# A change to a kernel

A Trainium2 kernel in raw Bass. Each change is traced through the code before it is run; then its result is given, and at the end why.

## The inputs

From the reference program:

~~~python
kernel_name = 'mk_xattn_ffn_d2_seqx_r8_46f43a'
~~~

The reference program's inputs, by name, type and shape:

~~~text
x: float32 [16, 256, 128]
ctx_1024: float32 [16, 1601, 128]
itok_BxS_0_7: int32 [16, 256]
itok_BxS_0_4092: int32 [16, 256]
L0_xattn_Wqj: float32 [128, 128]
L0_xattn_Wkj: float32 [128, 128]
L0_xattn_Wvj: float32 [128, 128]
L0_xattn_Wqi: float32 [128, 128]
L0_xattn_Wki: float32 [128, 128]
L0_xattn_Wvi: float32 [128, 128]
L0_xattn_Wout: float32 [128, 128]
L0_xattn_gain: float32 []
L0_xattn_council_weights: float32 [2]
L0_ffn_Wg: float32 [8, 128]
L0_ffn_bg: float32 [8]
L0_ffn_bias: float32 [8]
L0_ffn_W1: float32 [8, 512, 128]
L0_ffn_b1: float32 [8, 512]
L0_ffn_W2: float32 [8, 128, 512]
L0_ffn_b2: float32 [8, 128]
L0_ffn_Ws1: float32 [512, 128]
L0_ffn_bs1: float32 [512]
L0_ffn_Ws2: float32 [128, 512]
L0_ffn_bs2: float32 [128]
L1_xattn_Wq: float32 [128, 128]
L1_xattn_bq: float32 [128]
L1_xattn_Wk: float32 [128, 128]
L1_xattn_bk: float32 [128]
L1_xattn_Wv: float32 [128, 128]
L1_xattn_bv: float32 [128]
L1_xattn_Wo: float32 [128, 128]
L1_xattn_bo: float32 [128]
L1_ffn_Wm: float32 [128, 128]
L1_ffn_bm: float32 [128]
L1_ffn_expert_emb: float32 [16, 16]
L1_ffn_W1: float32 [16, 16, 64]
L1_ffn_b1: float32 [16, 64]
L1_ffn_W2: float32 [16, 64, 16]
L1_ffn_b2: float32 [16, 16]
L1_ffn_Wo: float32 [128, 128]
L1_ffn_bo: float32 [128]
~~~

## The kernel

This version passes the check below. Parts that the changes do not touch are left out, as marked.

~~~python
from contextlib import ExitStack
import numpy as np
import concourse.bass as bass
from concourse import mybir
F32 = mybir.dt.float32
F32R = mybir.dt.float32r
I32 = mybir.dt.int32
ALU = mybir.AluOpType
ACT = mybir.ActivationFunctionType
AX = mybir.AxisListType.X
P = 128
BATCH, SEQ, D = 16, 256, 128
CTX = 1601
TOKENS = BATCH * SEQ
TILES = TOKENS // P
BT = 4
BLOCK = BT * P
BLOCKS = TILES // BT
# ... lines 19 to 24 left out
CH = HID0 // P
HEADS, DK = 16, 8
HG = 4
GROUPS = HEADS // HG
KT = -(-CTX // P)
CTXP = KT * P
QT = SEQ // P
# ... lines 32 to 34 left out
KCH = [(i, min(512, CTX - i)) for i in range(0, CTX, 512)]
H1, E1, HD1, I1 = 8, 16, 16, 64
PAIRS = E1 // 2
HP = H1 // 2
class Chain:
    def __init__(self, eng, sem):
        self.eng, self.sem, self.base, self.n = eng, sem, 0, 0
    def mark(self, ins):
        ins.then_inc(self.sem, 1)
        self.n += 1
        return ins
    def settle(self):
        self.eng.wait_ge(self.sem, self.base + self.n)
    def step(self, ins):
        self.mark(ins)
        self.settle()
        return ins
    def at(self, base):
        self.base, self.n = base, 0
def wait(eng, sem, value, k=0, ring=0):
    if isinstance(value, int) and value <= 0:
        return
    eng.wait_ge(sem, value)
# ... lines 58 to 63 left out
def program(nc, io, phases="ABCD"):
    with ExitStack() as top:
        x_sb = top.enter_context(nc.sbuf_tensor("x_sb", [P, TILES, D], F32))
        ident = top.enter_context(nc.sbuf_tensor("ident", [P, P], F32))
# ... lines 68 to 93 left out
class Norm:
    def __init__(self, ctx, nc, tag):
        def sb(name, shape):
            return ctx.enter_context(nc.sbuf_tensor(f"{tag}_{name}", shape, F32))
# ... lines 98 to 131 left out
def gather_attention(nc, io, x_sb, ident, x_rows, loaded):
    with ExitStack() as ctx:
        def sb(name, shape, dt=F32):
            return ctx.enter_context(nc.sbuf_tensor("A_" + name, shape, dt))
        def ps(name, shape):
            return ctx.enter_context(nc.psum_tensor("A_" + name, shape, F32))
        def sem(name):
            return ctx.enter_context(nc.semaphore("A_" + name))
# ... lines 140 to 170 left out
        ps_o = [ps(f"ps_o{i}", [P, BT, D]) for i in range(2)]
# ... lines 172 to 186 left out
        s_shifted = sem("s_shifted")
# ... lines 188 to 195 left out
        with nc.Block() as block:
            @block.sync
            def _(sp):
                sp.dma_start(ptr[:], io["pointers"]).then_inc(s_ptr, 16)
                for h in range(2):
                    half = slice(h * TILES // 2, (h + 1) * TILES // 2)
# ... lines 202 to 227 left out
            def _(dve):
# ... lines 229 to 306 left out
                top_score, total, inverse = (soft[:, i, :, :] for i in range(3))
# ... lines 308 to 320 left out
                def mixes(k, parity, last, turn):
                    wait(dve, s_ztr, 2 * k - 1)
                    chain.at(before_mix + MIX * k)
                    for w in range(WIN):
                        for i in range(BT):
                            row = window[:, bass.ds(k * BT + i, 1), w, :].rearrange("p a d -> p (a d)")
                            for q in range(2):
                                to, weight = z[:, parity, i, q, :], probs[:, q, w, bass.ds(k * BT + i, 1)]
                                if w == 0:
                                    chain.mark(V.tensor_scalar(to, row, weight, None, ALU.mult))
                                else:
                                    ins = V.scalar_tensor_tensor(to, row, weight, to, ALU.mult, ALU.add)
# ... lines 333 to 335 left out
                def add_to_stream(k, parity):
                    dve.wait_ge(s_o, k + 1)
                    to = x_sb[:, bass.ds(k * BT, BT), :]
# ... lines 339 to 408 left out
def expert_layer(nc, io, x_sb, ident):
    with ExitStack() as ctx:
        def sb(name, shape, dt=F32):
            return ctx.enter_context(nc.sbuf_tensor("B_" + name, shape, dt))
        def ps(name, shape):
            return ctx.enter_context(nc.psum_tensor("B_" + name, shape, F32))
        def sem(name):
            return ctx.enter_context(nc.semaphore("B_" + name))
        w_up = sb("w_up", [P, GROUPS0, HID0])
        w_down = sb("w_down", [P, GROUPS0, CH, D])
        b_up = sb("b_up", [P, GROUPS0 * CH])
        b_down = sb("b_down", [GROUPS0, D])
        w_gate = sb("w_gate", [P, EXPERTS0])
        b_gate = sb("b_gate", [P, 2, EXPERTS0])
        order = sb("order", [P, EXPERTS0])
# ... lines 424 to 427 left out
        left = sb("left", [P, BT, EXPERTS0])
        best = sb("best", [P, BT])
        hit = sb("hit", [P, BT, EXPERTS0])
        chosen = sb("chosen", [P, 2, BT, EXPERTS0])
        gate = sb("gate", [P, 2, BT, GROUPS0])
        gate_t = sb("gate_t", [GROUPS0, 2, BLOCK])
        HB = 3
        hidden = sb("hidden", [P, HB, CH, BLOCK])
# ... lines 436 to 439 left out
        ps_e = [ps(f"ps_e{i}", [P, BT, D]) for i in range(2)]
# ... lines 441 to 457 left out
        with nc.Block() as block:
# ... lines 459 to 469 left out
            def _(pe):
# ... lines 471 to 476 left out
                def logits(k, parity):
# ... lines 478 to 490 left out
                def down(k, parity, e):
                    pe.wait_ge(s_hid, UPS * k + (e + 1) * CH)
                    wait(pe, s_acc, BT * (GROUPS0 * k + max(0, e - 1)))
                    for i in range(BT):
                        for c in range(CH):
                            dn = nc.tensor.matmul(ps_e[e % 2][:, i, :], hidden[:, e % HB, c, i * P:(i + 1) * P],
                                                  w_down[:, e, c, :], start=(c == 0),
                                                  stop=(c == CH - 1 and e < EXPERTS0))
                        if e == EXPERTS0:
                            dn = nc.tensor.matmul(ps_e[e % 2][:, i, :], gate_t[:, parity, i * P:(i + 1) * P],
                                                  b_down[:], start=False, stop=True)
                    dn.then_inc(s_down, 1)
# ... lines 503 to 552 left out
            def _(dve):
# ... lines 554 to 559 left out
                setup = chain.n
                dve.wait_ge(s_w, W_ALL)
                def normalize(k, parity):
                    wait(dve, s_tr, k - 1)
                    for i in range(BT):
                        norm.apply(nc, x_sb, k * BT + i, xn[:, parity, i, :]).then_inc(s_xn, 1)
                def scores(k):
                    dve.wait_ge(s_logit, k + 1)
                    chain.at(setup + STEPS * k)
                    for i in range(2):
                        src = ps_g[:, 0:BT * EXPERTS0].rearrange("p (i e) -> p i e", i=BT) if i == 0 else score[:]
                        ins = V.tensor_tensor(score[:], src, b_gate[:, i:i + 1, :].to_broadcast([P, BT, EXPERTS0]),
                                              ALU.add)
                        chain.step(ins) if i == 0 else ins.then_inc(s_z, 1)
                    dve.wait_ge(s_sig, k + 1)
                def gates(k, parity):
                    wide = [P, BT, EXPERTS0]
                    for n in range(2):
                        src = score if n == 0 else left
# ... lines 579 to 586 left out
                    V.tensor_tensor(gate[:, parity, :, 0:EXPERTS0], chosen[:, 0], score[:], ALU.mult).then_inc(s_gate, 1)
                    assert chain.n == STEPS, chain.n
                    dve.wait_ge(s_gate, k + 1)
                STEPS = 1 + 5 * 2 + 1 + 1
                def sums(k, parity, last, turn):
                    scores(k)
                    gates(k, parity)
                    for e in range(GROUPS0):
# ... lines 595 to 597 left out
                        if e == EXPERTS0:
                            V.tensor_tensor(acc[:], acc[:], ps_e[e % 2][:], ALU.add).then_inc(s_acc, BT)
                            dve.wait_ge(s_acc, BT * GROUPS0 * (k + 1))
                            to = x_sb[:, bass.ds(k * BT, BT), :]
                            V.tensor_tensor(to, to, acc[:], ALU.add).then_inc(s_x2, 1)
                            dve.wait_ge(s_x2, k + 1)
                            continue
                        for i in range(BT):
                            g = gate[:, parity, i, e:e + 1]
                            if e == 0:
                                ins = V.tensor_scalar(acc[:, i, :], ps_e[0][:, i, :], g, None, ALU.mult)
                            else:
                                ins = V.scalar_tensor_tensor(acc[:, i, :], ps_e[e % 2][:, i, :], g, acc[:, i, :],
                                                             ALU.mult, ALU.add)
                            ins.then_inc(s_acc, 1)
# ... lines 613 to 616 left out
def head_attention(nc, io, x_sb, ident):
    EXP_LIMIT = 60.0
    UNITS = GROUPS * KT
    PRING = 4
    LAG = 2
    with ExitStack() as ctx:
        def sb(name, shape, dt=F32):
            return ctx.enter_context(nc.sbuf_tensor("C_" + name, shape, dt))
        def ps(name, shape):
            return ctx.enter_context(nc.psum_tensor("C_" + name, shape, F32))
        def sem(name):
            return ctx.enter_context(nc.semaphore("C_" + name))
# ... lines 629 to 631 left out
        wo = sb("wo", [P, GROUPS, D])
# ... lines 633 to 666 left out
        ps_o = [ps(f"ps_o{i}", [P, SEQ]) for i in range(2)]
        ps_p = ps("ps_p", [P, 512])
# ... lines 669 to 675 left out
        s_job = sem("s_job")
        s_job_done = sem("s_job_done")
# ... lines 678 to 689 left out
        JOBS = ([("turn", 0), ("query", 0)] + [("key", i) for i in range(len(KCH))]
                + [("value", i) for i in range(0, KT, 4)] + [("place_query", g) for g in range(GROUPS)]
                + [("bound", 0), ("count", 0)])
        NJ = len(JOBS)
        SPLIT_JOB = 2 + len(KCH) - 1
        FIN_AT = {3: 0, 7: 1, 11: 2}
        JOB_AT = {12 + i + (9 if i > SPLIT_JOB else 0): i for i in range(NJ)}
# ... lines 697 to 708 left out
        with nc.Block() as block:
            @block.sync
            def _(sp):
# ... lines 712 to 717 left out
                for to, name in ((bv, "bv"), (bo, "bo")):
                    sp.dma_start(to[:], io["L1_xattn_" + name].partition_broadcast(P)).then_inc(s_w, 16)
                for p in range(2):
                    sp.dma_start(ctx_t[:, p, :], io["ctx_t"][p]).then_inc(s_ctx[p], 16)
                def place(p, parity, load):
# ... lines 723 to 727 left out
                    if load:
                        sp.wait_ge(s_job_done, NJ * (p + 1))
# ... lines 730 to 739 left out
            def loaded(eng, parity, turn):
                eng.wait_ge(s_ctx[parity], 16 * (turn + 1))
            def placed(eng, parity, turn):
                eng.wait_ge(s_placed[parity], 16 * 3 * GROUPS * (turn + 1))
            @block.tensor
            def _(pe):
                T = nc.tensor
# ... lines 747 to 752 left out
                def job(p, parity, turn, n):
                    kind, arg = JOBS[n]
                    wait(pe, s_job_done, NJ * p + n)
                    if kind == "turn":
                        pe.wait_ge(s_xn, QT * (p + 1))
                        for i in range(QT):
                            m = T.transpose(ps_p[:, i * P:(i + 1) * P], xn[:, i, :], ident[:])
                    elif kind == "query":
                        m = T.matmul(ps_p[:, 0:SEQ], wq[:], xt[:].rearrange("p i t -> p (i t)"), start=True, stop=True)
                    elif kind == "key":
                        if arg == 0:
                            loaded(pe, parity, turn)
                        at, width = KCH[arg]
                        m = T.matmul(ps_p[:, 0:width], wk[:], ctx_t[:, parity, at:at + width], start=True, stop=True)
                    elif kind == "value":
                        for kt in range(arg, min(arg + 4, KT)):
                            rows = min(P, CTX - kt * P)
                            m = T.matmul(ps_p[0:rows, (kt - arg) * D:(kt - arg + 1) * D],
                                         ctx_t[:, parity, kt * P:kt * P + rows], wv[:], start=True, stop=True)
                    elif kind == "place_query":
                        m = place_query(parity, arg)
                    elif kind == "bound":
                        m = T.matmul(ps_p[0:HEADS, 0:SEQ], head_sum[:], q_bound[:], start=True, stop=True)
                    else:
                        m = T.matmul(ps_p[0:1, 0:1], over[:, 1:2], ones[:], start=True, stop=True)
                    m.then_inc(s_job, 1)
                def maxima(p, parity, turn):
                    pe.wait_ge(s_job_done, NJ * (p + 1))
                    pe.sem_inc(s_seen_pe, 1)
                    wide = pe.value_load(flag[0:1, parity:parity + 1], min_val=0, max_val=HEADS)
                    with pe.If(wide > 0):
                        placed(pe, parity, turn)
                        for n, h, qt, i, at, width in top_rounds():
                            wait(pe, s_top_read, TOP_READS * p + n)
# ... lines 787 to 799 left out
                def scores(k, parity, n):
                    g, kt = divmod(n, KT)
                    wait(pe, s_exp, UNITS * k + n - 1)
# ... lines 803 to 806 left out
                def weigh(k, parity, n):
                    g, kt = divmod(n, KT)
                    pe.wait_ge(s_exp, UNITS * k + n + 1)
                    if kt == 0:
                        wait(pe, s_o_read, GROUPS * k + g - 1)
# ... lines 812 to 816 left out
                def finish(b, step):
                    wait(pe, s_fin_read, 3 * b + step)
# ... lines 819 to 828 left out
                def attend(k, parity, last, turn):
                    first = isinstance(k, int) and k == 0
                    for n in range(UNITS):
                        if n == 0:
                            pe.wait_ge(s_job_done, NJ * (k + 1))
# ... lines 834 to 857 left out
            def _(act):
                norm.root(nc, act)
                def exps(k, parity, last, turn):
                    for n in range(UNITS):
                        act.wait_ge(s_score, UNITS * k + n + 1)
                        wait(act, s_av, UNITS * k + n - PRING + 1)
# ... lines 864 to 867 left out
            def _(dve):
# ... lines 869 to 889 left out
                setup = chain.n
                def place_query(parity, g, sem_):
                    V.tensor_tensor(queries[:, parity, g, :, :],
                                    ps_p[:, 0:SEQ].unsqueeze(1).to_broadcast([P, HG, SEQ]),
                                    mask[:].unsqueeze(2).to_broadcast([P, HG, SEQ]), ALU.mult).then_inc(sem_, 1)
                def job(p, parity, turn, n):
                    kind, arg = JOBS[n]
                    first = isinstance(p, int) and p == 0
                    if kind == "turn":
                        wait(dve, s_job, NJ * (p - 1) + 1)
                        for i in range(QT):
                            norm.apply(nc, x_sb, QT * p + i, xn[:, i, :]).then_inc(s_xn, 1)
                    dve.wait_ge(s_job, NJ * p + n + 1)
                    done = None
                    if kind == "turn":
                        done = V.tensor_copy(xt[:].rearrange("p i t -> p (i t)"), ps_p[:, 0:SEQ])
                    elif kind == "query":
# ... lines 907 to 909 left out
                        done = V.tensor_tensor(q_lo[:], q_t[:], q_hi[:].bitcast(F32), ALU.subtract)
                    elif kind == "key":
                        at, width = KCH[arg]
                        evac = V.tensor_scalar(k_t[:, at:at + width], ps_p[:, 0:width], bqk[:, 1:2], None, ALU.add)
                        done = evac
                        if arg == len(KCH) - 1:
                            done = None
                            evac.then_inc(s_job_done, 1)
                            dve.wait_ge(s_job_done, NJ * p + n + 1)
# ... lines 919 to 929 left out
                            V.tensor_tensor(k_lo[:, 0:CTX], k, k_hi[:, 0:CTX].bitcast(F32),
                                            ALU.subtract).then_inc(s_split, 1)
                    elif kind == "value":
                        n_kt = min(arg + 4, KT) - arg
                        r = P if n_kt == 4 else rows
                        done = V.tensor_tensor(
# ... lines 936 to 941 left out
                    elif kind == "bound":
                        chain.step(V.tensor_reduce(over[0:HEADS, 0:1], ps_p[0:HEADS, 0:SEQ], AX, ALU.max))
                        done = V.tensor_scalar(over[0:HEADS, 1:2], over[0:HEADS, 0:1], EXP_LIMIT / SCORE_SCALE1, None, ALU.is_gt)
                    else:
                        done = V.tensor_copy(flag[0:1, parity:parity + 1], ps_p[0:1, 0:1])
                    if done is not None:
                        done.then_inc(s_job_done, 1)
                JOB_STEPS = 3 + 8 + 1
                def prepare(p, parity, turn, n):
                    if n == 0:
                        chain.at(setup + JOB_STEPS * p)
                    job(p, parity, turn, n)
                    if n == NJ - 1:
                        assert chain.n == JOB_STEPS, chain.n
                def maxima(p, parity):
                    dve.wait_ge(s_job_done, NJ * (p + 1))
                    dve.sem_inc(s_seen_dve, 1)
                    wide = dve.value_load(flag[0:1, parity:parity + 1], min_val=0, max_val=HEADS)
                    with dve.If(wide > 0):
# ... lines 961 to 965 left out
                        V.tensor_reduce(top_m[:], top_part[:], AX, ALU.max, negate=True).then_inc(s_top_read, 1)
                        dve.wait_ge(s_top, TOP_FILLS * p + TOPS + 1)
                        V.tensor_copy(minus_m[:], ps_p[0:HEADS, 0:SEQ]).then_inc(s_top_read, 1)
# ... lines 969 to 973 left out
                def take_o(b, g):
                    dve.wait_ge(s_av, UNITS * b + KT * (g + 1))
                    V.tensor_copy(o_t[:, g, :], ps_o[g % 2][:]).then_inc(s_o_read, 1)
                def finish(b, step):
                    dve.wait_ge(s_fin, 3 * b + step + 1)
                    if step < 2:
                        half = slice(2 * step, 2 * step + 2)
                        fin.step(V.reciprocal(inv[:, half, :].rearrange("p g q -> p (g q)"), ps_f[:]))
                        V.tensor_tensor(o_t[:, half, :], o_t[:, half, :], inv[:, half, :],
                                        ALU.mult).then_inc(s_fin_read, 1)
                    else:
                        to = x_sb[:, bass.ds(QT * b, QT), :]
                        fin.step(V.tensor_tensor(to, to, ps_f[:].rearrange("p (i d) -> p i d", i=BT)[:, 0:QT, :], ALU.add))
                        V.tensor_tensor(to, to, bo[:].unsqueeze(1).to_broadcast([P, QT, D]),
                                        ALU.add).then_inc(s_fin_read, 1)
                fin = Chain(dve, s_dve_fin)
                def attend(k, parity, last, turn):
                    first = isinstance(k, int) and k == 0
                    for n in range(UNITS):
                        if n > LAG and n % KT == LAG - 1:
                            take_o(k, n // KT - 1)
                        elif n == LAG - 1 and not first:
                            take_o(k - 1, GROUPS - 1)
                        if n in FIN_AT and not first:
                            fin.at(3 * (k - 1) + FIN_AT[n])
                            finish(k - 1, FIN_AT[n])
                        if n in JOB_AT and not last:
                            prepare(k + 1, 1 - parity, turn + parity, JOB_AT[n])
                        if n == MAXIMA_AT and not last:
                            maxima(k + 1, 1 - parity)
                for n in range(NJ):
                    prepare(0, 0, 0, n)
                maxima(0, 0)
                rounds(dve, BATCH, attend)
                take_o(BATCH - 1, GROUPS - 1)
                for step in range(3):
                    fin.at(3 * (BATCH - 1) + step)
                    finish(BATCH - 1, step)
                dve.wait_ge(s_fin_read, 3 * BATCH)
def head_experts(nc, io, x_sb, ident, out_rows):
    with ExitStack() as ctx:
        def sb(name, shape, dt=F32):
            return ctx.enter_context(nc.sbuf_tensor("D_" + name, shape, dt))
        def ps(name, shape):
# ... lines 1018 to 1023 stand in the diff
        RING = 8
        CHOICES = [P, BT * H1, E1]
        wm = sb("wm", [P, D])
        bm = sb("bm", [P, 1])
        emb = sb("emb", [P, P])
        w_up = sb("w_up", [P, 2, PAIRS, P])
        w_up_r = sb("w_up_r", [P, 2, PAIRS, P], F32R)
        part = sb("part", [P, 2])
        b_up = sb("b_up", [P, PAIRS])
        w_down = sb("w_down", [P, PAIRS, 32])
        b_down = sb("b_down", [P, EG])
        wo = sb("wo", [P, H1, D])
# ... lines 1036 to 1042 stand in the diff
        h_t = sb("h_t", [P, BLOCK])
        h_hi = sb("h_hi", [P, BLOCK], F32R)
        h_lo = sb("h_lo", [P, BLOCK], F32R)
        up_in = sb("up_in", [P, 2, HP, BLOCK], F32R)
        weight = sb("weight", CHOICES)
# ... lines 1048 to 1063 stand in the diff
        s_xn = sem("s_xn")
        s_job = sem("s_job")
        s_job_done = sem("s_job_done")
        s_shifted = sem("s_shifted")
        s_exp = sem("s_exp")
# ... lines 1069 to 1090 stand in the diff
                for to, name in ((wm, "Wm"), (bm, "bm"), (emb, "emb"), (w_up, "w_up"), (b_up, "b_up"), (part, "part"),
                                 (w_down, "w_down"), (b_down, "b_down"), (wo, "wo")):
                    sp.dma_start(to[:], io["L1_ffn_" + name]).then_inc(s_w, 16)
                sp.dma_start(bo[:], io["L1_ffn_bo"].partition_broadcast(P)).then_inc(s_w, 16)
# ... lines 1095 to 1101 stand in the diff
                    sp.dma_start(out_rows[:, bass.ds(k * BT, BT), :],
                                 x_sb[:, bass.ds(k * BT, BT), :]).then_inc(s_out, 16)
                sp.wait_ge(s_out, 16 * BLOCKS)
            W_ALL = 16 * 13
# ... lines 1106 to 1114 stand in the diff
                            m = T.transpose(ps_p[:, i * P:(i + 1) * P], xn[:, i, :], ident[:])
                    elif kind == "project":
                        m = T.matmul(ps_p[:], wm[:], xt[:], start=True, stop=True)
                    elif kind == "place_up":
                        T.matmul(ps_p[:], place_t[:, 0, arg, :], h_hi[:], start=True, stop=False)
                        m = T.matmul(ps_p[:], place_t[:, 1, arg, :], h_lo[:], start=False, stop=True)
                    elif kind == "logit":
                        for i in range(BT):
# ... lines 1123 to 1135 stand in the diff
                    wait(pe, s_hid, UNITS * k + u - 1)
                    for s in range(2):
                        m = T.matmul(ps_u[u % 2][:, s, :], w_up_r[:, s, pair, :], up_in[:, parity, hp, :],
                                     start=True, stop=True)
# ... lines 1140 to 1182 stand in the diff
                def exponent(p):
                    act.wait_ge(s_shifted, p + 1)
                    nc.scalar.activation(weight[:], weight[:], ACT.Exp).then_inc(s_exp, 1)
                def gelus(k, parity, last, turn):
                    for u in range(UNITS):
                        act.wait_ge(s_up, UNITS * k + u + 1)
                        wait(act, s_down, QUADS * k + u // 4 - 1)
                        nc.scalar.activation(hidden[:, u % RING, :, :], ps_u[u % 2][:], ACT.Gelu,
                                             bias=b_up[:, u % PAIRS:u % PAIRS + 1]).then_inc(s_hid, 1)
                        if u == EXP_AT and not last:
                            exponent(k + 1)
                exponent(0)
                rounds(act, BLOCKS, gelus)
            @block.vector
            def _(dve):
                chain = Chain(dve, s_dve)
                V = nc.vector
                dve.wait_ge(s_w, W_ALL)
# ... lines 1201 to 1207 stand in the diff
                chain.step(V.tensor_copy(hi_part, flat))
                chain.step(V.tensor_tensor(lo_part, flat, hi_part.bitcast(F32), ALU.subtract))
                chain.step(V.tensor_scalar(lo_part, lo_part, part[:, 1:2], None, ALU.mult))
                V.scalar_tensor_tensor(hi_part, hi_part.bitcast(F32), part[:, 0:1], lo_part, ALU.mult,
                                       ALU.add).then_inc(s_const, 1)
# ... lines 1213 to 1227 stand in the diff
                        chain.step(V.tensor_scalar(h_t[:], ps_p[:], bm[:], None, ALU.add))
                        chain.step(V.tensor_copy(h_hi[:], h_t[:]))
                        done = V.tensor_tensor(h_lo[:], h_t[:], h_hi[:].bitcast(F32), ALU.subtract)
                    elif kind == "place_up":
# ... lines 1232 to 1299 stand in the diff
    import concourse.bacc as bacc
    from concourse.bass_utils import run_bass_kernel_spmd
    arrays, shape = lay_out(inputs)
    nc = bacc.Bacc("TRN2", target_bir_lowering=False, num_devices=1)
    io = {n: nc.dram_tensor(n + "_dram", a.shape, mybir.dt.from_np(a.dtype), kind="ExternalInput").ap()
          for n, a in arrays.items()}
    io[_OUT] = nc.dram_tensor("out_dram", (TOKENS, D), F32, kind="ExternalOutput").ap()
    program(nc, io)
    r = run_bass_kernel_spmd(nc, [{n + "_dram": a for n, a in arrays.items()}], core_ids=[0])
    return r.results[0]["out_dram"].reshape(shape)
def lay_out(inputs):
    c = np.ascontiguousarray
    x = np.asarray(inputs["x"])
    a = {"x": c(x.reshape(TOKENS, D))}
    ctx = np.asarray(inputs["ctx_1024"])
    a["ctx"] = c(ctx.reshape(BATCH * CTX, D))
    a["pointers"] = c(np.asarray(inputs["itok_BxS_0_4092"]).reshape(TILES, P).T)
    a["ids"] = c(np.asarray(inputs["itok_BxS_0_7"]).reshape(TOKENS))
# ... lines 1318 to 1321 left out
    a["L0_xattn_WoutT"] = c(np.asarray(inputs["L0_xattn_Wout"]).T)
    a["L0_xattn_gain"] = c(np.asarray(inputs["L0_xattn_gain"]).reshape(1))
# ... lines 1324 to 1327 left out
    down = np.concatenate([get("L0_ffn_W2"), get("L0_ffn_Ws2")[None]])
# ... lines 1329 to 1341 left out
    strips[:, 0:DK] = get("L1_xattn_Wo").reshape(GROUPS, HG, DK, D).transpose(1, 2, 0, 3)
    a["L1_xattn_Wo_strips"] = strips.reshape(P, GROUPS, D)
# ... lines 1344 to 1347 left out
    for h in range(HEADS):
        g, j = divmod(h, HG)
# ... lines 1350 to 1352 left out
        for d in range(DK):
            for product, part in enumerate((0, 1, 0)):
                row = 32 * product + DK * j + d
                place[h * DK + d, part, g, row] = 1
                mask[row, j] = 1
    a["head_mask"] = mask
    a["spread_den"], a["place"], a["place_m"] = den, place, place_m
    a["head_sum"] = np.repeat(np.eye(HEADS, dtype=np.float32), DK, axis=0)
    blank = np.zeros
    f = np.float32
    a["L1_ffn_Wm"], a["L1_ffn_bm"] = c(get("L1_ffn_Wm")), c(get("L1_ffn_bm")[:, None])
# ... lines 1364 to 1377 stand in the diff
        w_down[s, :, :, s] = w2[:, s].transpose(1, 0, 2)
# ... lines 1379 to 1385 stand in the diff
    a["L1_ffn_b_down"] = c(get("L1_ffn_b2").reshape(2, P).T)
    a["L1_ffn_wo"] = c(np.tile(get("L1_ffn_Wo").reshape(H1, HD1, D).transpose(1, 0, 2), (8, 1, 1)))
    a["L1_ffn_bo"] = c(get("L1_ffn_bo"))
    a["order1"] = np.arange(E1, 0, -1, dtype=np.float32)
    return a, x.shape
~~~

## The check

Each version is built for the chip and then run in the instruction-level simulator with its race detector on. The run must end, and the outputs must be finite and agree with the reference within bounds. A version can fail by a data race, a semaphore race, a deadlock, NaN or inf, wrong values, a read of memory that it has not written, or a refusal by the build. The simulator fills memory that was never written with NaN and refuses most reads of bytes that still belong to an earlier tile.

## Change 1, to the kernel above

~~~diff
--- before.py
+++ after.py
@@ -1018,6 +1018,7 @@
             return ctx.enter_context(nc.psum_tensor("D_" + name, shape, F32))
         def sem(name):
             return ctx.enter_context(nc.semaphore("D_" + name))
+        HG1 = H1 // 2
         EG = 2
         QUADS = HP * EG
         UNITS = QUADS * 4
@@ -1036,7 +1037,7 @@
         bo = sb("bo", [P, D])
         order = sb("order", [P, E1])
         place_t = sb("place_t", [P, 2, HP, P], F32R)
-        place_g = sb("place_g", [P, H1, EG, P], F32R)
+        place_g = sb("place_g", [P, HG1, EG, P], F32R)
         norm = Norm(ctx, nc, "D")
         xn = sb("xn", [P, BT, D])
         xt = sb("xt", [P, BLOCK])
@@ -1048,16 +1049,18 @@
         left = sb("left", CHOICES)
         hit = sb("hit", CHOICES)
         chosen = sb("chosen", [P, 2] + CHOICES[1:])
+        top = sb("top", CHOICES[:2])
         best = sb("best", CHOICES[:2])
         total = sb("total", CHOICES[:2])
-        gate_hi = sb("gate_hi", [P, BLOCK], F32R)
-        gate_lo = sb("gate_lo", [P, BLOCK], F32R)
-        gate = sb("gate", [P, 2, H1, EG, BLOCK])
+        parts = sb("parts", [P, BT, 2, 2, HG1 * E1], F32R)
+        gate_t = sb("gate_t", [P, 2, 2, BLOCK], F32R)
+        gate = sb("gate", [P, 2, 2, BLOCK])
         hidden = sb("hidden", [P, RING, 2, BLOCK])
         gated = sb("gated", [P, 2, 2, BLOCK])
+        gated1 = sb("gated1", [P, 2, BLOCK])
         ps_p = ps("ps_p", [P, BLOCK])
         ps_u = [ps(f"ps_u{i}", [P, 2, BLOCK]) for i in range(2)]
-        ps_e = [ps(f"ps_e{i}", [P, BLOCK]) for i in range(2)]
+        ps_e = ps("ps_e", [P, 2, BLOCK])
         ps_o = ps("ps_o", [P, BT, D])
         s_w = sem("s_w")
         s_const = sem("s_const")
@@ -1069,22 +1072,31 @@
         s_up = sem("s_up")
         s_hid = sem("s_hid")
         s_down = sem("s_down")
+        s_read = sem("s_read")
         s_gated = sem("s_gated")
+        s_parts = sem("s_parts")
         s_wo = sem("s_wo")
         s_x4 = sem("s_x4")
         s_dve = sem("s_dve")
         s_dve_x = sem("s_dve_x")
         s_out = sem("s_out")
-        JOBS = ([("turn", 0), ("project", 0)] + [("place_up", i) for i in range(HP)] + [("logit", 0), ("turn_gate", 0)]
-                + [("place_gate", (h, eg)) for h in range(H1) for eg in range(EG)])
-        NJ = len(JOBS)
-        GATE_JOB = 7
-        JOB_AT = {i + (7 if i >= GATE_JOB else 0): i for i in range(NJ)}
-        assert max(JOB_AT) < UNITS
-        EXP_AT = 9
+        PREPARE = {0: ("turn", 0), 3: ("project", 0), 4: ("logit", 0), 7: ("place_up", 0), 8: ("place_up", 1),
+                   11: ("place_up", 2), 12: ("place_up", 3), 28: ("turn_gate", 0), 31: ("turn_gate", 1)}
+        NPREP = len(PREPARE)
+        GATES = {4 * v + 1 + s: ("place_gate", (v, s)) for v in range(QUADS) for s in range(2)}
+        NGATE = len(GATES)
+        EXP_AT, SPLIT_AT = 6, 23
+        CHOOSE_AT = {8: (0, 1, 2), 10: (3,), 11: (4, 5), 12: (6,), 14: (7,), 15: (8, 9), 16: (10, 11), 18: (12,),
+                     19: (13, 14), 20: (15,)}
         DOWN_AT = {(4 * (v + 1) + 1) % UNITS: v for v in range(QUADS)}
-        OUT_AT = {(4 * (v + 1) + 3) % UNITS: v for v in range(QUADS)}
-        X_AT = 4
+        ADD_AT = {(4 * (v + 1) + 2) % UNITS: v for v in range(1, QUADS, EG)}
+        OUT_AT = {(4 * (v + 1) + 4) % UNITS: v // EG for v in range(1, QUADS, EG)}
+        X_AT = 6
+        def jobs(last):
+            at = {**GATES, **({} if last else PREPARE)}
+            return {u: (n, at[u]) for n, u in enumerate(sorted(at))}
+        def jobs_before(k):
+            return NPREP + (NPREP + NGATE) * k
         with nc.Block() as block:
             @block.sync
             def _(sp):
@@ -1095,7 +1107,7 @@
                 sp.dma_start(order[:], io["order1"].partition_broadcast(P)).then_inc(s_w, 16)
                 sp.dma_start(hidden[:, 0, :, :].rearrange("p a b -> p (a b)"),
                              io["place_t"].rearrange("p a b c -> p (a b c)")).then_inc(s_w, 16)
-                sp.dma_start(hidden[:, 1:3, :, :].rearrange("p a b c -> p (a b c)"),
+                sp.dma_start(hidden[:, 1, :, :].rearrange("p a b -> p (a b)"),
                              io["place_g"].rearrange("p a b c -> p (a b c)")).then_inc(s_w, 16)
                 with sp.Fori(0, BLOCKS) as k:
                     sp.wait_ge(s_x4, k + 1)
@@ -1106,9 +1118,8 @@
             @block.tensor
             def _(pe):
                 T = nc.tensor
-                def job(p, parity, n):
-                    kind, arg = JOBS[n]
-                    wait(pe, s_job_done, NJ * p + n)
+                def job(p, parity, n, kind, arg):
+                    wait(pe, s_job_done, n)
                     if kind == "turn":
                         pe.wait_ge(s_xn, BT * (p + 1))
                         for i in range(BT):
@@ -1123,13 +1134,15 @@
                             m = T.matmul(ps_p[:, i * P:(i + 1) * P], h_t[:, i * P:(i + 1) * P], emb[:],
                                          start=True, stop=True)
                     elif kind == "turn_gate":
+                        pe.wait_ge(s_parts, p + 1)
                         for i in range(BT):
                             m = T.transpose(ps_p[:, i * P:(i + 1) * P],
-                                            weight[:, i * H1:(i + 1) * H1, :].rearrange("p h e -> p (h e)"), ident[:])
+                                            parts[:, i, arg].rearrange("p a e -> p (a e)").bitcast(F32), ident[:])
                     else:
-                        h, eg = arg
-                        T.matmul(ps_p[:], place_g[:, h, eg, :], gate_hi[:], start=True, stop=False)
-                        m = T.matmul(ps_p[:], place_g[:, h, eg, :], gate_lo[:], start=False, stop=True)
+                        v, s = arg
+                        half, h = divmod(v // EG * 2 + s, HG1)
+                        m = T.matmul(ps_p[:], place_g[:, h, v % EG, :], gate_t[:, parity, half, :],
+                                     start=True, stop=True)
                     m.then_inc(s_job, 1)
                 def up(k, parity, u):
                     hp, pair = divmod(u, PAIRS)
@@ -1140,43 +1153,53 @@
                     m.then_inc(s_up, 1)
                 def down(k, v):
                     pe.wait_ge(s_hid, UNITS * k + 4 * v + 4)
-                    wait(pe, s_gated, QUADS * k + v)
+                    wait(pe, s_read, QUADS * k + v)
                     for s in range(2):
                         for i in range(4):
-                            m = T.matmul(ps_e[s][32 * i:32 * i + 32, :], w_down[:, v % EG * 4 + i, :],
+                            m = T.matmul(ps_e[32 * i:32 * i + 32, s, :], w_down[:, v % EG * 4 + i, :],
                                          hidden[:, (4 * v + i) % RING, s, :], start=True, stop=True)
                     m.then_inc(s_down, 1)
-                def out(k, v):
-                    pe.wait_ge(s_gated, QUADS * k + v + 1)
-                    if v == 0:
+                def out(k, hp):
+                    pe.wait_ge(s_gated, HP * k + hp + 1)
+                    if hp == 0:
                         wait(pe, s_x4, k)
                     for s in range(2):
                         for i in range(BT):
-                            m = T.matmul(ps_o[:, i, :], gated[:, v % 2, s, i * P:(i + 1) * P], wo[:, v // EG * 2 + s, :],
-                                         start=(v == 0 and s == 0 and i == 0), stop=(v == QUADS - 1 and s == 1),
+                            m = T.matmul(ps_o[:, i, :], gated[:, hp % 2, s, i * P:(i + 1) * P], wo[:, hp * 2 + s, :],
+                                         start=(hp == 0 and s == 0 and i == 0), stop=(hp == HP - 1 and s == 1),
                                          skip_group_check=True)
                     m.then_inc(s_wo, 1)
                 def experts(k, parity, last, turn):
                     first = isinstance(k, int) and k == 0
-                    pe.wait_ge(s_job_done, NJ * (k + 1))
+                    at = jobs(last)
+                    pe.wait_ge(s_job_done, jobs_before(k))
                     for u in range(UNITS):
                         up(k, parity, u)
-                        for table, visit in ((DOWN_AT, down), (OUT_AT, out)):
-                            if u in table:
-                                v = table[u]
-                                if v < QUADS - 1:
-                                    visit(k, v)
-                                elif not first:
-                                    visit(k - 1, v)
-                        if u in JOB_AT and not last:
-                            job(k + 1, 1 - parity, JOB_AT[u])
+                        if u in at:
+                            n, (kind, arg) = at[u]
+                            if kind == "place_gate":
+                                job(k, parity, jobs_before(k) + n, kind, arg)
+                            else:
+                                job(k + 1, 1 - parity, jobs_before(k) + n, kind, arg)
+                        if u in DOWN_AT:
+                            v = DOWN_AT[u]
+                            if v < QUADS - 1:
+                                down(k, v)
+                            elif not first:
+                                down(k - 1, v)
+                        if u in OUT_AT:
+                            hp = OUT_AT[u]
+                            if hp < HP - 1:
+                                out(k, hp)
+                            elif not first:
+                                out(k - 1, hp)
                 pe.wait_ge(s_w, W_ALL)
                 pe.wait_ge(s_const, 1)
-                for n in range(NJ):
-                    job(0, 0, n)
+                for n, u in enumerate(sorted(PREPARE)):
+                    job(0, 0, n, *PREPARE[u])
                 rounds(pe, BLOCKS, experts)
                 down(BLOCKS - 1, QUADS - 1)
-                out(BLOCKS - 1, QUADS - 1)
+                out(BLOCKS - 1, HP - 1)
             @block.scalar
             def _(act):
                 norm.root(nc, act)
@@ -1201,7 +1224,7 @@
                 chain.mark(V.tensor_copy(place_t[:].rearrange("p a b c -> p (a b c)"),
                                          hidden[:, 0, :, :].rearrange("p a b -> p (a b)")))
                 chain.mark(V.tensor_copy(place_g[:].rearrange("p a b c -> p (a b c)"),
-                                         hidden[:, 1:3, :, :].rearrange("p a b c -> p (a b c)")))
+                                         hidden[:, 1, :, :].rearrange("p a b -> p (a b)")))
                 lo_part = hidden[:, 3:5, :, :].rearrange("p a b c -> p (a b c)")
                 flat = w_up[:].rearrange("p s e i -> p (s e i)")
                 hi_part = w_up_r[:].rearrange("p s e i -> p (s e i)")
@@ -1213,15 +1236,12 @@
                 dve.wait_ge(s_const, 1)
                 norm.statistics(nc, dve, chain, x_sb)
                 setup = chain.n
-                def bc(small):
-                    return small.unsqueeze(2).to_broadcast(CHOICES)
-                def job(p, parity, n):
-                    kind, arg = JOBS[n]
+                def job(p, parity, n, kind, arg):
                     if kind == "turn":
-                        wait(dve, s_job, NJ * (p - 1) + 1)
+                        wait(dve, s_job, n - NPREP - NGATE + 1 if not isinstance(n, int) or n > 0 else 0)
                         for i in range(BT):
                             norm.apply(nc, x_sb, BT * p + i, xn[:, i, :]).then_inc(s_xn, 1)
-                    dve.wait_ge(s_job, NJ * p + n + 1)
+                    dve.wait_ge(s_job, n + 1)
                     if kind == "turn":
                         done = V.tensor_copy(xt[:], ps_p[:])
                     elif kind == "project":
@@ -1232,68 +1252,119 @@
                         done = V.tensor_copy(up_in[:, parity, arg, :], ps_p[:])
                     elif kind == "logit":
                         logits = ps_p[:].rearrange("p (a e) -> p a e", e=E1)
-                        chain.step(V.tensor_reduce(best[:], logits, AX, ALU.max))
-                        V.tensor_tensor(weight[:], logits, bc(best[:]), ALU.subtract).then_inc(s_shifted, 1)
+                        chain.step(V.tensor_reduce(top[:], logits, AX, ALU.max))
+                        wait(dve, s_parts, p)
+                        V.tensor_tensor(weight[:], logits, top[:].unsqueeze(2).to_broadcast(CHOICES),
+                                        ALU.subtract).then_inc(s_shifted, 1)
+                        dve.wait_ge(s_shifted, p + 1)
+                        done = V.tensor_copy(top[:, 0:1], top[:, 0:1])
+                    elif kind == "turn_gate":
+                        done = V.tensor_copy(gate_t[:, parity, arg, :], ps_p[:])
+                    else:
+                        v, s = arg
+                        done = V.tensor_copy(gate[:, v % 2, s, :], ps_p[:])
+                    done.then_inc(s_job_done, 1)
+                def split_gates(p, n):
+                    wait(dve, s_job, n)
+                    chain.settle()
+                    w = weight[:].rearrange("p (t q h) e -> p t q (h e)", t=BT, q=2)
+                    chain.step(V.tensor_copy(parts[:, :, :, 0, :], w))
+                    V.tensor_tensor(parts[:, :, :, 1, :], w, parts[:, :, :, 0, :].bitcast(F32),
+                                    ALU.subtract).then_inc(s_parts, 1)
+                def bc(small):
+                    return small.unsqueeze(2).to_broadcast(CHOICES)
+                def choose(p, step):
+                    if step == 0:
                         dve.wait_ge(s_exp, p + 1)
-                        chain.step(V.tensor_reduce(total[:], weight[:], AX, ALU.add))
-                        chain.step(V.reciprocal(total[:], total[:]))
-                        chain.step(V.tensor_tensor(weight[:], weight[:], bc(total[:]), ALU.mult))
-                        wide_order = order[:].unsqueeze(1).to_broadcast(CHOICES)
-                        for r in range(2):
-                            src = weight if r == 0 else left
-                            chain.step(V.tensor_reduce(best[:], src[:], AX, ALU.max))
-                            chain.step(V.tensor_tensor(hit[:], src[:], bc(best[:]), ALU.is_equal))
-                            chain.step(V.tensor_tensor(hit[:], hit[:], wide_order, ALU.mult))
-                            chain.step(V.tensor_reduce(best[:], hit[:], AX, ALU.max))
-                            chain.step(V.tensor_tensor(chosen[:, r], hit[:], bc(best[:]), ALU.is_equal))
-                            if r == 0:
-                                chain.step(V.scalar_tensor_tensor(left[:], chosen[:, 0], -2.0, weight[:], ALU.mult,
-                                                                  ALU.add))
-                        chain.step(V.tensor_tensor(chosen[:, 0], chosen[:, 0], chosen[:, 1], ALU.add))
-                        done = V.tensor_tensor(weight[:], weight[:], chosen[:, 0], ALU.mult)
-                    elif kind == "turn_gate":
-                        chain.step(V.tensor_copy(gate_hi[:], ps_p[:]))
-                        done = V.tensor_tensor(gate_lo[:], ps_p[:], gate_hi[:].bitcast(F32), ALU.subtract)
+                        chain.mark(V.tensor_reduce(total[:], weight[:], AX, ALU.add))
+                        return
+                    chain.settle()
+                    r, kind = divmod(step - 3, 6)
+                    if step == 1:
+                        ins = V.reciprocal(total[:], total[:])
+                    elif step == 2:
+                        ins = V.tensor_tensor(weight[:], weight[:], bc(total[:]), ALU.mult)
+                    elif step == 14:
+                        ins = V.tensor_tensor(chosen[:, 0], chosen[:, 0], chosen[:, 1], ALU.add)
+                    elif step == 15:
+                        ins = V.tensor_tensor(weight[:], weight[:], chosen[:, 0], ALU.mult)
+                    elif kind == 0:
+                        ins = V.tensor_reduce(best[:], (weight if r == 0 else left)[:], AX, ALU.max)
+                    elif kind == 1:
+                        ins = V.tensor_tensor(hit[:], (weight if r == 0 else left)[:], bc(best[:]), ALU.is_equal)
+                    elif kind == 2:
+                        ins = V.tensor_tensor(hit[:], hit[:], order[:].unsqueeze(1).to_broadcast(CHOICES), ALU.mult)
+                    elif kind == 3:
+                        ins = V.tensor_reduce(best[:], hit[:], AX, ALU.max)
+                    elif kind == 4:
+                        ins = V.tensor_tensor(chosen[:, r], hit[:], bc(best[:]), ALU.is_equal)
                     else:
-                        done = V.tensor_copy(gate[:, parity, arg[0], arg[1], :], ps_p[:])
-                    done.then_inc(s_job_done, 1)
-                JOB_STEPS = 2 + 4 + 11 + 1 + 1
-                def prepare(p, parity, n):
-                    if n == 0:
-                        chain.at(setup + JOB_STEPS * p)
-                    job(p, parity, n)
-                    if n == NJ - 1:
-                        assert chain.n == JOB_STEPS, chain.n
+                        ins = V.scalar_tensor_tensor(left[:], chosen[:, 0], -2.0, weight[:], ALU.mult, ALU.add)
+                    chain.mark(ins)
+                CHOICE_STEPS = 16
+                STEPS = 2 + 1 + 1 + CHOICE_STEPS
                 def gating(k, parity, v):
                     dve.wait_ge(s_down, QUADS * k + v + 1)
-                    wait(dve, s_wo, QUADS * k + v - 1)
-                    for s in range(2):
-                        ins = V.scalar_tensor_tensor(gated[:, v % 2, s, :], ps_e[s][:], b_down[:, v % EG:v % EG + 1],
-                                                     gate[:, parity, v // EG * 2 + s, v % EG, :], ALU.add, ALU.mult)
-                    ins.then_inc(s_gated, 1)
+                    if v % EG == 0:
+                        wait(dve, s_wo, HP * k + v // EG - 1)
+                        to = gated[:, v // EG % 2]
+                    else:
+                        wait(dve, s_gated, HP * k + v // EG)
+                        to = gated1[:]
+                    V.scalar_tensor_tensor(to, ps_e[:], b_down[:, v % EG:v % EG + 1], gate[:, v % 2],
+                                           ALU.add, ALU.mult).then_inc(s_read, 1)
+                def add_groups(k, v):
+                    dve.wait_ge(s_read, QUADS * k + v + 1)
+                    to = gated[:, v // EG % 2]
+                    V.tensor_tensor(to, to, gated1[:], ALU.add).then_inc(s_gated, 1)
                 def add_to_stream(k):
-                    dve.wait_ge(s_wo, QUADS * (k + 1))
+                    dve.wait_ge(s_wo, HP * (k + 1))
                     to = x_sb[:, bass.ds(BT * k, BT), :]
                     V.tensor_tensor(to, to, ps_o[:], ALU.add).then_inc(s_dve_x, 1)
                     dve.wait_ge(s_dve_x, k + 1)
                     V.tensor_tensor(to, to, bo[:].unsqueeze(1).to_broadcast([P, BT, D]), ALU.add).then_inc(s_x4, 1)
                 def experts(k, parity, last, turn):
                     first = isinstance(k, int) and k == 0
+                    at = jobs(last)
+                    chain.at(setup + STEPS * (k + 1))
                     for u in range(UNITS):
+                        if u in CHOOSE_AT and not last:
+                            for step in CHOOSE_AT[u]:
+                                choose(k + 1, step)
+                        if u == SPLIT_AT and not last:
+                            split_gates(k + 1, jobs_before(k))
+                        if u in at:
+                            n, (kind, arg) = at[u]
+                            if kind == "place_gate":
+                                job(k, parity, jobs_before(k) + n, kind, arg)
+                            else:
+                                job(k + 1, 1 - parity, jobs_before(k) + n, kind, arg)
                         if u in DOWN_AT:
                             v = DOWN_AT[u]
                             if v < QUADS - 1:
                                 gating(k, parity, v)
                             elif not first:
                                 gating(k - 1, 1 - parity, v)
+                        if u in ADD_AT:
+                            v = ADD_AT[u]
+                            if v < QUADS - 1:
+                                add_groups(k, v)
+                            elif not first:
+                                add_groups(k - 1, v)
                         if u == X_AT and not first:
                             add_to_stream(k - 1)
-                        if u in JOB_AT and not last:
-                            prepare(k + 1, 1 - parity, JOB_AT[u])
-                for n in range(NJ):
-                    prepare(0, 0, n)
+                    if not last:
+                        assert chain.n == STEPS, chain.n
+                chain.at(setup)
+                for n, u in enumerate(sorted(PREPARE)):
+                    if PREPARE[u] == ("turn_gate", 0):
+                        for step in range(CHOICE_STEPS):
+                            choose(0, step)
+                        split_gates(0, 0)
+                    job(0, 0, n, *PREPARE[u])
                 rounds(dve, BLOCKS, experts)
                 gating(BLOCKS - 1, 1, QUADS - 1)
+                add_groups(BLOCKS - 1, QUADS - 1)
                 add_to_stream(BLOCKS - 1)
 _OUT = "out"
 def kernel(**inputs):
@@ -1364,14 +1435,14 @@
     emb, emb_bd = get("L1_ffn_expert_emb"), blank((H1, HD1, H1, E1), f)
     w1, w_up = get("L1_ffn_W1").reshape(PAIRS, 2, HD1, I1), blank((2, 4, HD1, 2, PAIRS, 2, I1), f)
     w2, w_down = get("L1_ffn_W2").reshape(PAIRS, 2, I1, HD1), blank((2, I1, PAIRS, 2, HD1), f)
-    place_t, place_g = blank((H1, HD1, 2, HP, 2, 4, HD1), f), blank((H1, E1, H1, 2, E1 // 2, HD1), f)
+    place_t, place_g = blank((H1, HD1, 2, HP, 2, 4, HD1), f), blank((2, H1 // 2, E1, H1 // 2, 2, E1 // 2, HD1), f)
     for h in range(H1):
         emb_bd[h, :, h] = emb
         for d in range(HD1):
             for product in range(4):
                 place_t[h, d, product % 2, h // 2, h % 2, product, d] = 1
         for e in range(E1):
-            place_g[h, e, h, e // 8, e % 8, :] = 1
+            place_g[:, h % (H1 // 2), e, h % (H1 // 2), e // 8, e % 8, :] = 1
     for s in range(2):
         for product in range(4):
             w_up[s, product, :, s] = w1.transpose(2, 0, 1, 3)
@@ -1379,7 +1450,7 @@
     a["L1_ffn_emb"] = emb_bd.reshape(P, P)
     a["L1_ffn_w_up"] = w_up.reshape(P, 2, PAIRS, P)
     a["L1_ffn_w_down"] = w_down.reshape(P, PAIRS, 32)
-    a["place_t"], a["place_g"] = place_t.reshape(P, 2, HP, P), place_g.reshape(P, H1, 2, P)
+    a["place_t"], a["place_g"] = place_t.reshape(P, 2, HP, P), place_g.reshape(P, H1 // 2, 2, P)
     low = np.tile(np.repeat(np.array([0, 0, 1, 1], f), HD1), 2)
     a["L1_ffn_part"] = c(np.stack([1 - low, low], axis=1))
     a["L1_ffn_b_up"] = c(get("L1_ffn_b1").reshape(PAIRS, P).T)
~~~

### Trace

1. The hunks in order.
 - D allocations: `place_g` is halved. `gate_hi`, `gate_lo` and the wide `gate` give way to `top`, `parts`, `gate_t`, `gate` [P,2,2,512] and `gated1`. `ps_e` becomes one [P,2,512] tensor.
 - Semaphores and tables: `s_read` and `s_parts` are new. `PREPARE`, `GATES`, `CHOOSE_AT`, `DOWN_AT`, `ADD_AT` and `OUT_AT` replace `JOB_AT`.
 - sync: the `place_g` staging shrinks to `hidden[:, 1]`.
 - PE: `job`, `down`, `out` and `experts` are renumbered.
 - DVE: `choose`, `split_gates`, `gating` and `add_groups` are new or rewritten, and so is the tail.
 - Host: `place_g` is rebuilt with hi/lo rows.

2. Constants: QUADS=8, UNITS=32, HP=4. `PREPARE` holds u=0,3,4,7,8,11,12,28,31, nine jobs. `GATES` holds u=1,2,5,6,...,29,30, sixteen jobs, never colliding. `jobs_before(k)` = 9+25k: 9, 34, ..., 184 at k=7. The last block has only the 16 gate jobs, numbered 184 to 199.

3. Does PSUM fit? `ps_p` takes 1 bank, `ps_u` 4, `ps_e` 2, `ps_o` 1: eight. Each matmul into `ps_e[32*i:32*i+32, s, :]` is 512 fp32, one bank. SBUF loses far more (the 64 KiB `gate`) than it gains. Closed.

4. Are shapes and values right? `place_g` is 4*2*128 = 1024 elements, equal to `hidden[:, 1]`'s 2*512. `parts[:, i, arg]` flattens to 2*64 = 128 columns in order (hi/lo, h, e), and the host's rows are (2, 4, 16) in the same order; one product therefore sums hi and lo. `divmod(v // EG * 2 + s, HG1)` gives v=0,s=0 -> (0,0) and v=7,s=1 -> (1,3). The values hold.

5. Chain count: project takes 2 steps, logit 1, `choose` 16 marks, `split_gates` 1: 20 = `STEPS`. In the prologue `chain.at(setup)` gives the same 20, and block k restarts from setup+20(k+1). Closed.

6. Does turn's xn wait go wrong? At k=0, n=9: 9-25+1 = -15, so `wait` returns. However the prologue DVE already waited `s_job` 1, so turn 0's transposes are done. At k=1, n=34 the value is 10, past job 9. Closed.

7. `weight`, `parts`, `top`: logit at u=4 waits `s_parts` p before overwriting `weight`; `choose` step 0 waits `s_exp`; each later step settles the chain. `split_gates` waits `s_job` 9+25k, which covers the older `turn_gate` at u=31. `turn_gate` on PE waits `s_parts`. Closed.

8. Can the engines block? At u=1 PE issues up, job, then `down` of the previous v=7; DVE does job, then gating. At u=4 PE's `out` needs `s_gated` from DVE's u=2. DVE's u=6 add needs that out. ACT's exponent at u=6 needs logit at u=4, and DVE's choose at u=8 follows it. ACT's hidden wait 8k+u//4-1 matches the ring of 8. No cycle appears.

9. `gated` and `gated1`: even v waits `s_wo`, odd v waits `s_gated`, `add_groups` waits `s_read`, and `down` waits `s_read` 8k+v before reusing `ps_e`. Closed.

10. Is a `gate` slot overwritten while an earlier gating reads it? The writer for v runs at u=4v+1, the reader of v-2 at u=4v-3. DVE's job at u=4v-2 comes after that read, and its `s_job_done` is awaited by PE's next job, whose `s_job` DVE awaits. The Trainium skill gives VectorE a strict FIFO with a pipeline flush between ops, so that chain covers the read. Closed.

11. Is a `gate` slot written before its gating reads it? Writer and reader are both DVE, so a semaphore must carry the dependency; the Trainium skill's VectorE page warns that the DRAIN does not make a same-engine read-after-write safe.
 - v=0: copies at u=1,2. At u=5 PE runs `wait(pe, s_job_done, n)` for its next job, which covers u=2's copy, and then `down`, whose `s_down` gating awaits. Ordered.
 - v=7 of a middle block: copies at u=29,30. PE's job at u=31 and `pe.wait_ge(s_job_done, jobs_before(k))` of the next block come before `down(k - 1, 7)`. Ordered.

12. v=7 of the last block, k=7: job 198 at u=29 writes `gate[:, 1, 0]`, job 199 at u=30 writes `gate[:, 1, 1]`. PE's job 199 waits `s_job_done` 199, which covers job 198's copy only. There is no job at u=31 and no next block. PE then runs `down(BLOCKS - 1, QUADS - 1)`, waiting `s_hid` 256 and `s_read` 63. `s_read` 63 comes from gating v=6 at u=29, issued before job 199's copy.

13. Does another wait cover copy 199? DVE's `gating(BLOCKS - 1, 1, QUADS - 1)` waits `s_down` 64, from that `down`, and `s_gated` 31, from the add at u=26. `s_hid` comes from ACT, which waits `s_up` and `s_down` only. No wait reaches `s_job_done` 200. Between copy and read DVE issues no other compute: u=30 has no gating, u=31 has nothing. The read of `gate[:, v % 2]` takes in s=1, just written. The removed PE-side chain (`NJ * (k + 1)` at the top of the block) had covered all gates beforehand.

14. The body of `rounds` is left out; it calls the given function, and the printed tail shows no settle. In time the copy would likely land long before `s_down` 64, so the numbers could come out right, but nothing orders the pair.

15. Forecast: everything else closes, and the unordered read-after-write on `gate[:, 1, 1]` stands on every schedule. A race detector that treats same-engine DVE dependencies as needing a semaphore should report it in the tail. Doubt remains only over whether left-out lines supply an order.

Verdict before the run: it fails with a data race (chance of passing: 17 in 100).

### Result

The version failed with a data race.

~~~text
RaceCondition: Single-core race (core 0)
READ(D_gate) without proper synchronization with prior op WRITE(D_gate) which is DVE instruction #2497, but this READ is only synchronized with DVE instructions through #2496.
Prior Instruction I-14999 : DVE TensorCopy wait:S[D_s_job]>=200 out=[dt.float32@D_gate_set+1536:[[2048, 128], [1, 512]]] in=[dt.float32@D_ps_p_set:[[512, 128], [1, 512]]]  update:S[D_s_job_done]++1
Current Instruction I-15002 : DVE TensorScalarPtr wait:S[D_s_gated]>=31 out=[dt.float32@D_gated1_set:[[1024, 128], [1, 1024]]] in=[dt.float32@D_ps_e_set:[[1024, 128], [1, 1024]], dt.float32@D_b_down_set+1:[[2, 128], [1, 1]], dt.float32@D_gate_set+1024:[[2048, 128], [1, 1024]]] op0=AluOpType.add reverse0=False op1=AluOpType.mult reverse1=False apply_transpose=False is_tensor_scalar_addr=False is_scalar_tensor_tensor=True is_tensor_tensor_scan=False negate_second_output=False  update:S[D_s_read]++1
~~~

## Trying a fix

Steps 12 and 13 found it: write I-14999, DVE #2497, is copy 199, while read I-15002 is covered only through #2496. The tail must supply `s_job_done` 200 before `gating(BLOCKS - 1, 1, QUADS - 1)`; earlier visits already inherit that cover from PE's next job or block.

~~~diff
--- before.py
+++ after.py
@@ -1364,4 +1364,5 @@
                     job(0, 0, n, *PREPARE[u])
                 rounds(dve, BLOCKS, experts)
+                dve.wait_ge(s_job_done, jobs_before(BLOCKS - 1) + NGATE)
                 gating(BLOCKS - 1, 1, QUADS - 1)
                 add_groups(BLOCKS - 1, QUADS - 1)
~~~

The wait comes to 184 + 16 = 200, exactly the number of increments that `s_job_done` receives, and copy 199 supplies the last one without needing anything from the tail, so it can neither hang nor miss the write. It adds no memory. After the read only `add_groups`, the last `out`, `add_to_stream` and the store remain, each with its own wait; the remaining risk is a value mismatch that the race hid. Chance of passing: 92 in 100.

The patched version passed the check.

The run confirms that the wait for 200 orders the last copy before the tail's read and that the check finds no second fault behind it; on a chip the patched version was not run. It is a cure: the new wait holds back that one gating until the write which it reads has landed, and no part of the change is given up. The same wait could stand under `if last:` at the end of DVE's `experts`.

## Why change 1 failed

The deciding rule is on the Trainium skill's VectorE page: the DRAIN does not make a same-engine read-after-write safe. Before the change, `pe.wait_ge(s_job_done, NJ * (k + 1))` covered a block's gates before its first `up`. The skill's stale reads were measured on back-to-back ops; here the reader first waits for the tail `down`'s matmuls, which nothing orders after the copy, so harm on a chip is unclear.

The trace in hindsight. Steps 12 and 13 decided it: the tail has no job after 199, and no wait reaches `s_job_done` 200.

Step 13's "ACT, which waits `s_up` and `s_down` only" is false: `exponent` also waits `s_shifted`, though not in the last block. Step 1's list of tables that replace `JOB_AT` wrongly includes `DOWN_AT`, whose line the diff leaves unchanged. None of this alters the finding.

Step 14 rested on the left-out body of `rounds`; the message settles that it supplied no order for this pair, and that the detector wants one between these two DVE instructions.

To carry over. When a change moves producer jobs from one block ahead into the consuming block, recheck the tail after the last block: the completion of the final same-engine write may have been covered only by the next job or the next block's opening wait.
